# A change to a kernel

A Trainium2 kernel in raw Bass. Each change is traced through the code before it is run; then its result is given, and at the end why.

## The inputs

The reference program's inputs, by name, type and shape:

~~~text
x: float32 [2, 1024, 256]
cond_1024: float32 [2, 256]
L0_cond_router_w: float32 [8, 256]
L0_cond_router_t_w: float32 [8, 256]
L0_cond_router_bias: float32 [8]
L0_cond_sw1: float32 [512, 256]
L0_cond_sw3: float32 [512, 256]
L0_cond_sw2: float32 [256, 512]
L0_cond_rw1: float32 [8, 128, 256]
L0_cond_rw2: float32 [8, 256, 128]
L0_attn_inproj_f: float32 [256, 1024]
L0_attn_conv_w_f: float32 [512, 4]
L0_attn_conv_b_f: float32 [512]
L0_attn_xproj_f: float32 [512, 48]
L0_attn_dt_w_f: float32 [16, 512]
L0_attn_dt_b_f: float32 [512]
L0_attn_Alog_f: float32 [512, 16]
L0_attn_Dp_f: float32 [512]
L0_attn_outproj_f: float32 [512, 256]
L0_attn_inproj_b: float32 [256, 1024]
L0_attn_conv_w_b: float32 [512, 4]
L0_attn_conv_b_b: float32 [512]
L0_attn_xproj_b: float32 [512, 48]
L0_attn_dt_w_b: float32 [16, 512]
L0_attn_dt_b_b: float32 [512]
L0_attn_Alog_b: float32 [512, 16]
L0_attn_Dp_b: float32 [512]
L0_attn_outproj_b: float32 [512, 256]
L0_attn_gate_w: float32 [512, 256]
L0_attn_gate_b: float32 [256]
L0_attn_proj_w: float32 [256, 256]
L0_attn_proj_b: float32 [256]
L0_ffn_phi: float32 [256, 64, 32]
L0_ffn_W: float32 [64, 256, 256]
L0_ffn_b: float32 [64, 256]
~~~

## The kernel

This version passes the check below. Parts that the changes do not touch are left out, as marked.

~~~python
import itertools
from contextlib import ExitStack
import numpy as np
import concourse.bass as bass
from concourse import mybir
F32 = mybir.dt.float32
F32R = mybir.dt.float32r
ALU = mybir.AluOpType
ACT = mybir.ActivationFunctionType
AX_X = mybir.AxisListType.X
P = 128
BATCH, SEQ, DM = 2, 1024, 256
TOKENS = BATCH * SEQ
CT = 512
KC = DM // P
SHARED, EXPERTS, EXPERT_H, TOP_K = 512, 8, 128, 2
SU = SHARED // P
UNITS = SU + EXPERTS
def split_products(nc, out, lhs, rhs, first, last):
    for i, (x, y) in enumerate(((0, 0), (0, 1), (1, 0))):
        mm = nc.tensor.matmul(out, lhs[x], rhs[y], start=first and i == 0, stop=last and i == 2)
    return mm
def wait(eng, semaphore, value):
    if isinstance(value, int) and value <= 0:
        return
    eng.wait_ge(semaphore, value)
def moe_phase(nc, a, cond, ahead):
    with ExitStack() as ctx:
        def sb(name, shape, dtype=F32):
            return ctx.enter_context(nc.sbuf_tensor("moe_" + name, shape, dtype))
        def ps(name, shape):
            return ctx.enter_context(nc.psum_tensor("moe_" + name, shape, F32))
        def sem(name):
            return ctx.enter_context(nc.semaphore("moe_" + name))
# ... lines 35 to 63 left out
        bias = sb("bias", [P, EXPERTS])
# ... lines 65 to 94 left out
        pieces = [flat.rearrange("p (d t c) -> p d t c", d=DC // KC, t=TAPS)
# ... lines 96 to 100 left out
        def _(sp):
            def load_raw(d):
                wait(sp, fold_done, len(pieces) * d)
                sp.dma_start(raw[:], a["inwu"][d]).then_inc(raw_in, 16)
                sp.dma_start(rw1[:].rearrange("p k c -> p (k c)"), a["convw"][d].partition_broadcast(P)).then_inc(raw_in, 16)
            def store_folded(d):
                sp.wait_ge(fold_done, len(pieces) * (d + 1))
                for i, piece in enumerate(pieces):
                    half, c = divmod(i, KC)
                    sp.dma_start(ahead.fold[d][:, half * DC // 2:(half + 1) * DC // 2, c], piece).then_inc(ahead.folded, 16)
            for dst, src in ((temb, a["temb_T"]), (rout_t, a["router_t_T"]), (rout, a["router_T"])):
                sp.dma_start(dst[:], src).then_inc(loaded_router, 16)
            for c in range(NC):
                sp.dma_start(xT[:, :, c * CT:(c + 1) * CT], a["xT"][:, :, c * CT:(c + 1) * CT]).then_inc(loaded_x[c], 16)
            sp.dma_start(bias[:], a["router_bias"].partition_broadcast(P)).then_inc(loaded_tri, 16)
            for dst, src in ((tri, a["tri"]), (ident, a["ident"])):
                sp.dma_start(dst[:], src).then_inc(loaded_tri, 16)
            for i, (dst, src) in enumerate(((sw1, a["sw1T"]), (sw3, a["sw3T"]), (sw2, a["sw2T"]), (rw1, a["rw1T"]),
                                            (rw2, a["rw2T"]))):
# ... lines 120 to 125 stand in the diff
                b, h = divmod(c, CB)
                if c == 2:
# ... lines 128 to 136 stand in the diff
                                 ).then_inc(stored[0][cc], 16)
                    sp.wait_ge(turned_back, KC * c + cc + 1)
                    sp.dma_start(cond[2 * b + 1, :, cc, (CB - 1 - h) * CT:(CB - h) * CT], rev_sb[:, cc, :]
                                 ).then_inc(stored[1][cc], 16)
                if c < 2:
                    store_folded(c)
                if c == 0:
                    load_raw(1)
            for slot in stored[0] + stored[1]:
                sp.wait_ge(slot, 16 * NC)
        @block.tensor
        def _(pe):
            pe.wait_ge(loaded_router, 3 * 16)
            pe.wait_ge(wide_made, 1)
            for b in range(BATCH):
                for k in range(KC):
                    mm = nc.tensor.matmul(t_part[:, b, :], temb_wide[:, k, b, :], rout_t[:, k, :],
                                          start=(k == 0), stop=(k == KC - 1))
            mm.then_inc(t_done, 1)
            for t in range(NT):
                if t % (CT // P) == 0:
                    pe.wait_ge(loaded_x[t * P // CT], 16)
                for k in range(KC):
                    mm = nc.tensor.matmul(logits[:, t, :], xT[:, k, t * P:(t + 1) * P], rout[:, k, :],
                                          start=(k == 0), stop=(k == KC - 1))
            mm.then_inc(logits_done, 1)
            pe.wait_ge(ident_done, 1)
            def chunk(c, first_chunk=False):
                xs = [[x_s[i][:, k, bass.ds(c * CT, CT)] for i in range(2)] for k in range(KC)]
                def hidden(u):
# ... lines 167 to 176 left out
                    for k in range(KC):
                        mm = split_products(nc, value, [w[:, k, u * P:(u + 1) * P] for w in w1_s], xs[k], k == 0, k == KC - 1)
                    mm.then_inc(first_done, 1)
                    if u < SU:
                        for k in range(KC):
                            mm = split_products(nc, factor, [w[:, k, u * P:(u + 1) * P] for w in w3_s], xs[k],
                                                k == 0, k == KC - 1)
                    else:
                        for t in range(CT // P):
                            for i in range(2):
                                gates = comb_s[i][:, t, u - SU:u - SU + 1].to_broadcast([P, P])
                                mm = nc.tensor.matmul(factor[:, t * P:(t + 1) * P], gates, ident_s[:],
                                                      start=(i == 0), stop=(i == 1))
                    mm.then_inc(first_done, 1)
                def project(u):
# ... lines 192 to 194 left out
                    for cc in range(KC):
                        if u == 0:
                            wait(pe, second_read, KC * c)
                        mm = split_products(nc, second[:, cc, :], [w[:, u, cc * P:(cc + 1) * P] for w in w2_s],
                                            [h[:, u % HB, :] for h in hid_s], u == 0, u == UNITS - 1)
                        if u == UNITS - 1:
                            mm.then_inc(second_done, 1)
                        elif cc == KC - 1:
                            mm.then_inc(hid_used, 1)
# ... lines 204 to 213 left out
        def _(act):
            def high(s):
# ... lines 216 to 221 left out
                nc.scalar.activation(part(s, 0), SPLITS[s][0], ACT.Copy).then_inc(high_done, 1)
# ... lines 223 to 225 left out
            nc.scalar.activation(ident_s[:], ident[:], ACT.Copy).then_inc(ident_done, 1)
            act.wait_ge(summed, 1)
            nc.scalar.activation(prob[:], score[:], ACT.Sigmoid).then_inc(probs_done, 1)
            def high_hidden(c, u):
# ... lines 230 to 232 left out
                else:
                    wait(act, second_done, KC * c)
                nc.scalar.activation(hid_s[0][:, u % HB, :], hid[:, u % 2, :], ACT.Copy).then_inc(hid_high, 1)
            def chunk(c, first_chunk=False):
                for u in range(UNITS):
                    act.wait_ge(first_done, 2 * (UNITS * c + u) + 1)
                    act.wait_ge(hid_done, UNITS * c + u + 2)
                    nc.scalar.activation(act_h[:, u % 2, :], first[:, u % 3, 0, :],
                                         ACT.Silu if u < SU else ACT.Gelu).then_inc(act_done, 1)
# ... lines 242 to 246 left out
                for cc in range(KC):
# ... lines 248 to 250 left out
                    nc.scalar.activation(out_sb[:, cc, :], second[:, cc, :], ACT.Copy,
                                         scale=1.0 / (1 + TOP_K)).then_inc(second_read, 1)
# ... lines 253 to 271 left out
        def _(dve):
# ... lines 273 to 309 left out
            def chunk(c):
                wait(dve, first_done, 2 * UNITS * c)
# ... lines 312 to 320 left out
                for u in range(UNITS):
                    dve.wait_ge(first_done, 2 * (UNITS * c + u) + 2)
                    dve.wait_ge(act_done, UNITS * c + u + 1)
                    wait(dve, hid_split, UNITS * c + u - 1)
                    nc.vector.tensor_tensor(hid[:, u % 2, :], act_h[:, u % 2, :], first[:, u % 3, 1, :],
                                            ALU.mult).then_inc(hid_done, 1)
# ... lines 327 to 329 left out
                for cc in range(KC):
                    dve.wait_ge(second_read, KC * c + cc + 1)
                    wait(dve, stored[1][cc], 16 * c)
# ... lines 333 to 336 left out
DIN, NST, DTR, TAPS = 512, 16, 16, 4
DC = DIN // P
GROUPS = 2 * BATCH
HALVES = SEQ // CT
D32 = 32
NG, NJ, NI = P // D32, NST * D32 // P, P // D32
# ... lines 343 to 345 left out
REPS = 5
# ... lines 347 to 349 left out
IWR = 2
# ... lines 351 to 361 left out
def pe_chores(k, p, r):
    n = k + 1
    more, done = n < GROUPS, k > 0
# ... lines 365 to 395 left out
class GateLoads:
    def __init__(self, nc, ctx):
        self.weights = ctx.enter_context(nc.sbuf_tensor("gate_weights", [P, 2 * KC, DM], F32))
        self.bias = ctx.enter_context(nc.sbuf_tensor("gate_bias", [P, KC], F32))
        self.loaded = ctx.enter_context(nc.semaphore("gate_loaded"))
    def load(self, sp, a):
        for dst, name in ((self.weights, "gatew"), (self.bias, "gateb")):
            sp.dma_start(dst[:], a[name]).then_inc(self.loaded, 16)
class FirstLoads:
    def __init__(self, nc, ctx, fold):
        def sb(name, shape):
            return ctx.enter_context(nc.sbuf_tensor("scan_" + name, shape, F32))
        self.fold = fold
        self.inwz = sb("inwz", [P, KC, DIN])
        self.inwf = sb("inwf", [P, IWR, KC, TAPS, P])
        self.xw = sb("xw", [P, 2, DC, XROWS])
        self.dtw = sb("dtw", [DTR + 1, 2, DIN])
# ... lines 413 to 427 stand in the diff
    def load_tokens(self, sp, cond, k):
        sp.dma_start(self.xin[k % 2][:, :, TAPS - 1:], cond[k]).then_inc(self.xin_in[k % 2], 16)
def mamba_phase(nc, a, cond, bc_rows, dd_rows, y_all, ahead):
    with ExitStack() as ctx:
        def sb(name, shape):
            return ctx.enter_context(nc.sbuf_tensor("scan_" + name, shape, F32))
        def ps(name, shape):
# ... lines 435 to 442 stand in the diff
        ident, sel = sb("ident", [P, P]), sb("sel", [P, D32])
        diag = sb("diag", [P, 2, DC, P])
        half_cb = sb("half_cb", [P, 2, DC])
        uc = sb("uc", [P, 2, DC, SEQ])
        sz = sb("sz", [P, SEQ])
        dbl = sb("dbl", [XROWS, SEQ])
        dd = sb("dd", [P, 2, SEQ])
        rep = sb("rep", [P, REPS, 2, SEQ])
        bc = sb("bc", [P, NJ, 2, SEQ])
# ... lines 452 to 457 stand in the diff
        vecs, inwz_in, inwf_in, xin_in = ahead.vecs, ahead.inwz_in, ahead.inwf_in, ahead.xin_in
        consts_in, outw_in, zeroed, halved, neg_done, diag_done = (sem(n) for n in (
            "consts_in", "outw_in", "zeroed", "halved", "neg_done", "diag_done"))
# ... lines 461 to 466 stand in the diff
        rep_in = [sem(f"rep_in{i}") for i in range(REPS)]
        da_done, scan_done, dbu_done = sem("da_done"), sem("scan_done"), sem("dbu_done")
        hc_done, pool_hc_done = sem("hc_done"), sem("pool_hc_done")
        ysum_done, yg_done, yo_stored = sem("ysum_done"), sem("yg_done"), sem("yo_stored")
        USES = bank_uses()
        def ready(eng, *key):
            bank, use = USES[key]
            eng.wait_ge(bank_ready[bank], use)
            return pb[:, bank, :], bank_free[bank]
# ... lines 476 to 481 stand in the diff
        block = ctx.enter_context(nc.Block())
        @block.sync
        def _(sp):
            def store_rows(k):
                freed(sp, *(("x", k, h) for h in range(HALVES)))
                sp.dma_start(bc_rows[k], dbl[BC_LO:BC_LO + 2 * NST, :]).then_inc(bc_out, 16)
            def load_rows(k, j):
                sp.wait_ge(bc_out, 16 * (k + 1))
                if k > 0:
                    end = UPP * (DC * k - 1) + NI * (j + 1)
                    sp.wait_ge(dbu_done, end)
# ... lines 493 to 499 stand in the diff
                sp.dma_start(dd_rows[w % 2], dd[:]).then_inc(dd_out, 16)
            def load_rep(w, i):
                sp.wait_ge(dd_out, 16 * (w + 1))
                e = NI * w + i
                if e >= REPS:
                    old_w, old_i = divmod(e - REPS, NI)
                    last = UPP * old_w + NI * (NJ - 1) + old_i
                    sp.wait_ge(da_done, last + 1)
# ... lines 508 to 514 stand in the diff
                ahead.load_u_weights(sp, q)
            def store_out(k, h):
                freed(sp, *(("o", k, cc, h) for cc in range(KC)))
                sp.dma_start(y_all[k][:, :, h * CT:(h + 1) * CT], yo[:]).then_inc(yo_stored, 16)
            def z_used(k):
                for h in range(HALVES):
                    bank, use = USES["z", k, DC - 1, h]
# ... lines 522 to 539 stand in the diff
                    w = DC * k + p
                    if p == 0 and k > 0:
                        load_rows(k, NJ - 1)
                        store_out(k - 1, 0)
                    nxt = {1: DC * n + IWR, 2: DC * (n + 1)}.get(p, PERIODS)
                    if nxt < PERIODS:
                        load_u_weights(nxt)
                    if p == DC - 1 and n < GROUPS:
                        store_rows(n)
# ... lines 549 to 557 left out
                    if p == 0 and k > 0:
                        store_out(k - 1, 1)
                        sp.dma_start(outw[:], a["outw"][k % 2]).then_inc(outw_in, 16)
# ... lines 561 to 569 left out
                store_out(GROUPS - 1, h)
            sp.wait_ge(yo_stored, 16 * HALVES * GROUPS)
        @block.tensor
        def _(pe):
            def claim(key):
                bank, use = USES[key]
                wait(pe, bank_free[bank], use - 1)
                return pb[:, bank, :], bank_ready[bank]
            def in_proj(k, dc, h, part=None):
# ... lines 579 to 585 stand in the diff
                out = pb[:, bank, :]
                taps = range(TAPS) if part is None else range(TAPS // 2 * part, TAPS // 2 * (part + 1))
                for t in taps:
                    for c in range(KC):
                        mm = nc.tensor.matmul(out, inwf[:, q % IWR, c, t, :], xin[k % 2][:, c, h * CT + t:h * CT + t + CT],
# ... lines 591 to 599 stand in the diff
                mm.then_inc(done, 1)
            def step_size(k, dc, h):
                out, done = claim(("t", k, dc, h))
                freed(pe, *(("x", k, i) for i in range(HALVES)))
                nc.tensor.matmul(out, dtw[:, k % 2, dc * P:(dc + 1) * P], dbl[0:DTR + 1, h * CT:(h + 1) * CT],
                                 start=True, stop=True).then_inc(done, 1)
            def z_gate(k, dc, h):
                out, done = claim(("z", k, dc, h))
                pe.wait_ge(inwz_in, 16 * (k + 1))
                for c in range(KC):
                    mm = nc.tensor.matmul(out, inwz[:, c, dc * P:(dc + 1) * P],
                                          xin[k % 2][:, c, TAPS - 1 + h * CT:TAPS - 1 + (h + 1) * CT],
                                          start=(c == 0), stop=(c == KC - 1))
                mm.then_inc(done, 1)
            def out_proj(k, cc, h):
                out, done = claim(("o", k, cc, h))
                pe.wait_ge(yg_done, DC * (k + 1))
                pe.wait_ge(outw_in, 16 * (k + 1))
                for dc in range(DC):
                    mm = nc.tensor.matmul(out, outw[:, dc, cc * P:(cc + 1) * P], uc[:, k % 2, dc, h * CT:(h + 1) * CT],
                                          start=(dc == 0), stop=(dc == DC - 1))
                mm.then_inc(done, 1)
            def skip(k, dc):
                wait(pe, yg_done, DC * k + dc)
# ... lines 624 to 626 left out
            def add_states(s0):
# ... lines 628 to 630 left out
                        pe.wait_ge(pool_hc_done, by_pool(s + 1))
                    else:
                        pe.wait_ge(hc_done, by_dve(s + 1))
                last = s0 % UPP == UPP - NI
                for h in range(HALVES):
                    for i in range(NI):
                        mm = nc.tensor.matmul(ysum[i * D32:(i + 1) * D32, h, :], sel[:],
                                              hc[:, (s0 + i) % HCR, h * CT:(h + 1) * CT],
                                              start=False, stop=last, tile_position=(0, i * D32))
# ... lines 640 to 648 stand in the diff
                for p in range(DC):
                    for r in range(NJ):
                        for kind, *args in pe_chores(k, p, r):
                            does[kind](*args)
                        add_states(UPP * (DC * k + p) + NI * r)
            for kind, *args in BACK:
                does[kind](*args)
        @block.scalar
        def _(act):
            def conv(k, dc, h):
                x, _ = ready(act, "u", k, dc, h)
                if k >= 2 and dc == 0 and h == 0:
                    for hh in range(HALVES):
                        for cc in range(KC):
                            bank, use = USES["o", k - 2, cc, hh]
                            act.wait_ge(bank_ready[bank], use)
                own = uc[:, k % 2, dc, h * CT:(h + 1) * CT]
                n = HALVES * (DC * k + dc) + h
# ... lines 667 to 672 stand in the diff
                    wait(act, bc_out, 16 * k)
                    nc.scalar.activation(dbl[:, h * CT:(h + 1) * CT], x[0:XROWS, :], ACT.Identity, bias=one_row[:]
                                         ).then_inc(free, 1)
            def step_in(k, dc):
                w = DC * k + dc
                wait(act, dd_out, 16 * w)
                for h in range(HALVES):
                    x, free = ready(act, "t", k, dc, h)
                    nc.scalar.activation(dd[:, 0, h * CT:(h + 1) * CT], x, ACT.Abs).then_inc(soft, 1)
                    nc.scalar.activation(dd[:, 1, h * CT:(h + 1) * CT], x, ACT.Relu).then_inc(free, 1)
            def step_exp(w):
# ... lines 684 to 690 stand in the diff
                x, _ = ready(act, "z", k, dc, h)
                wait(act, yg_done, DC * k + dc)
                nc.scalar.activation(sz[:, h * CT:(h + 1) * CT], x, ACT.Tanh, scale=0.5).then_inc(thz_done, 1)
            def decay(s):
                w, r = divmod(s, UPP)
                i, e = r % NI, NI * w + r % NI
                if r < NI:
                    act.wait_ge(rep_in[e % REPS], 16 * (e // REPS + 1))
# ... lines 699 to 701 left out
                        act.wait_ge(scan_done, old + 1)
                    else:
                        act.wait_ge(hc_done, by_dve(old + 1))
                k, dc = divmod(w, DC)
                nc.scalar.activation(hs[:, s % HSR, :], rep[:, e % REPS, 0, :], ACT.Exp,
                                     scale=neg_a[:, k % 2, NI * dc + i, r // NI:r // NI + 1]).then_inc(da_done, 1)
            def out_rows(k, cc, h):
                n = HALVES * k + h
# ... lines 710 to 722 stand in the diff
            act.wait_ge(neg_done, 2)
            for w in range(PERIODS):
                k, p = divmod(w, DC)
                for r in range(UPP):
                    decay(UPP * w + r)
                    if w + 1 < PERIODS and r == STEP_IN_AT:
                        step_in(*divmod(w + 1, DC))
                    if r == TANH_Z_AT:
# ... lines 731 to 746 left out
        def _(pool):
            def inputs(s):
                w, r = divmod(s, UPP)
                j, e = r // NI, NI * w + r % NI
                if r < NI:
                    pool.wait_ge(rep_in[e % REPS], 16 * (e // REPS + 1))
                if w % DC == 0 and r % NI == 0:
                    pool.wait_ge(bc_in[j], 2 * 16 * (w // DC + 1))
                wait(pool, scan_done, s - DBR + 1)
                nc.gpsimd.tensor_tensor(dbu[:, s % DBR, :], rep[:, e % REPS, 1, :], bc[:, j, 0, :], ALU.mult
                                        ).then_inc(dbu_done, 1)
            def weigh(s):
# ... lines 759 to 783 stand in the diff
                    inputs(s)
# ... lines 785 to 793 stand in the diff
        @block.vector
        def _(dve):
            def conv(k, dc, h):
                n = HALVES * (DC * k + dc) + h
                dve.wait_ge(sig_done, n + 1)
                x, free = ready(dve, "u", k, dc, h)
                own = uc[:, k % 2, dc, h * CT:(h + 1) * CT]
                nc.vector.scalar_tensor_tensor(own, x, vec[:, k % 2, 0, dc:dc + 1], own, ALU.add, ALU.mult
                                               ).then_inc(free, 1)
            def gate_in(k, dc, h):
                dve.wait_ge(thz_done, HALVES * (DC * k + dc) + h + 1)
                x, free = ready(dve, "z", k, dc, h)
                own = sz[:, h * CT:(h + 1) * CT]
                nc.vector.scalar_tensor_tensor(own, own, 1.0, x, ALU.add, ALU.mult).then_inc(free, 1)
            def gate_out(w):
# ... lines 809 to 812 left out
            def scan(s):
                dve.wait_ge(da_done, s + 1)
                dve.wait_ge(dbu_done, s + 1)
                if pool_unit(s):
                    wait(dve, ysum_done, s - HCR + 1)
# ... lines 818 to 820 left out
            def weigh(s):
                w, r = divmod(s, UPP)
                dve.wait_ge(scan_done, s + 1)
                if w % DC == 0:
                    dve.wait_ge(bc_in[r // NI], 2 * 16 * (w // DC + 1))
                wait(dve, ysum_done, s - HCR + 1)
                nc.vector.tensor_tensor(hc[:, s % HCR, :], hs[:, s % HSR, :], bc[:, r // NI, 1, :], ALU.mult
                                        ).then_inc(hc_done, 1)
# ... lines 829 to 837 stand in the diff
                    scan(UPP * w + r)
                    if w > 0 and r == GATE_OUT_AT:
                        gate_out(w - 1)
                    if r == GATE_IN_AT:
                        for h in range(HALVES):
                            gate_in(k, p, h)
                    if (p, r) in CONV_AT and k + 1 < GROUPS:
                        conv(k + 1, *CONV_AT[p, r])
                    if not pool_unit(UPP * w + r):
                        weigh(UPP * w + r)
            gate_out(PERIODS - 1)
def mamba_inputs(i):
    g = {k[8:]: np.asarray(v) for k, v in i.items() if k.startswith("L0_attn_")}
    def both(f):
        return np.stack([f(g, "_f"), f(g, "_b")])
    def by_partition(v):
        return v.reshape(2, DC, P).transpose(2, 0, 1)
    def x_weights(w):
# ... lines 856 to 862 stand in the diff
        "convw": both(lambda g, d: g["conv_w" + d].reshape(DC, P, TAPS).transpose(0, 2, 1).reshape(-1)),
        "xw": both(lambda g, d: x_weights(g["xproj" + d])).transpose(1, 0, 2, 3),
# ... lines 865 to 871 stand in the diff
NCH = NP // CT
MT = SEQ // P
JT = CT // P
XPT = P // SLOTS
FAR = 1.0e30
def mix_phase(nc, a, y_all, x1_rows, x1_stored, kept, gates):
    xt_s, xm_s = kept["xt_s"], kept["xm_s"]
    with ExitStack() as ctx:
        def sb(name, shape):
            return ctx.enter_context(nc.sbuf_tensor("mix_" + name, shape, F32))
        def ps(name, shape):
            return ctx.enter_context(nc.psum_tensor("mix_" + name, shape, F32))
        def sem(name):
            return ctx.enter_context(nc.semaphore("mix_" + name))
# ... lines 886 to 916 left out
        def piece_low(engine, eng, u):
            b, cc = divmod(u, KC)
            eng.wait_ge(xt_high, u + 1)
            engine.tensor_tensor(xt_s[1][:, cc, b, :], xm_t[:, cc, b, :], xt_s[0][:, cc, b, :].bitcast(F32), ALU.subtract
                                 ).then_inc(xt_low, 1)
        def mix(engine, eng, c):
            for k in range(KC):
                eng.wait_ge(gate_done, KC * c + k + 1)
                eng.wait_ge(dif_done, KC * c + k + 1)
                engine.tensor_tensor(dif[:, c, k, :], dif[:, c, k, :], gate[:, c % 2, k, :], ALU.mult
                                        ).then_inc(mul_done, 1)
            for k in range(KC):
                eng.wait_ge(mul_done, KC * c + k + 1)
                if c >= 2:
                    eng.wait_ge(proj_mm, KC * (c - 1))
                engine.tensor_tensor(y[:, c % 2, k, :], dif[:, c, k, :], backward(yb, k, c), ALU.add
                                        ).then_inc(y_done, 1)
        TG = MT // 2
        block = ctx.enter_context(nc.Block())
        @block.sync
        def _(sp):
            for c in range(NC):
# ... lines 939 to 944 left out
                if c == 0:
                    gates.load(sp, a)
                    for dst, name in ((pw, "projw"), (prb, "projb"), (rv, "temb_T"), (kept["ident"], "ident")):
                        sp.dma_start(dst[:], a[name]).then_inc(loaded_c, 16)
# ... lines 949 to 960 left out
        def _(pe):
            def gate_sums(c):
# ... lines 963 to 965 left out
                for cc in range(KC):
                    for k in range(2 * KC):
                        rhs = yf[:, k, c * CT:(c + 1) * CT] if k < KC else backward(yb, k - KC, c)
                        mm = nc.tensor.matmul(pg[:, c % 2, cc, :], gw[:, k, cc * P:(cc + 1) * P], rhs,
                                              start=(k == 0), stop=(k == 2 * KC - 1))
                    mm.then_inc(gate_mm, 1)
            def project(c):
                pe.wait_ge(y_done, KC * (c + 1))
                for cc in range(KC):
                    if c >= 1:
                        pe.wait_ge(res_done, KC * (c - 1) + cc + 1)
                    for k in range(KC):
                        mm = nc.tensor.matmul(pp[:, cc, :], pw[:, k, cc * P:(cc + 1) * P], y[:, c % 2, k, :],
                                              start=(k == 0), stop=(k == KC - 1))
                    mm.then_inc(proj_mm, 1)
            def turn(g):
                b, kind, j = g // (2 * TG), g // TG % 2, g % TG
# ... lines 983 to 988 left out
                for q in range(4):
                    cc, m = q % 2, 2 * j + q // 2
                    src = x1[:, cc, b * SEQ:(b + 1) * SEQ] if kind == 0 else xm_t[:, cc, b, :]
                    mm = nc.tensor.transpose(tr[:, g % 2, q * P:(q + 1) * P], src[:, m * P:(m + 1) * P], kept["ident"][:])
# ... lines 993 to 1008 left out
        def _(act):
# ... lines 1010 to 1027 left out
            def turned_out(g):
                b, kind, j = g // (2 * TG), g // TG % 2, g % TG
# ... lines 1030 to 1172 left out
def ffn_phase(nc, a, x1_rows, kept, out):
    xt_s, xm_s, half_sum, phi, phi_s, ident = (kept[n] for n in ("xt_s", "xm_s", "half_sum", "phi", "phi_s", "ident"))
    loaded_phi, phi_split = kept["loaded_phi"], kept["phi_split"]
    with ExitStack() as ctx:
        def sb(name, shape, dtype=F32):
            return ctx.enter_context(nc.sbuf_tensor("ffn_" + name, shape, dtype))
        def ps(name, shape):
            return ctx.enter_context(nc.psum_tensor("ffn_" + name, shape, F32))
        def sem(name):
            return ctx.enter_context(nc.semaphore("ffn_" + name))
# ... lines 1183 to 1251 left out
        def _(pe):
# ... lines 1253 to 1274 left out
            def gather(c, m, b):
# ... lines 1276 to 1279 left out
                for cc in range(KC):
                    mm = split_products(nc, sl[:, b, cc, :], [x[:, b, m, cc * P:(cc + 1) * P] for x in xm_s],
                                        [w[:, m % 2, :] for w in tanh_s], m == 0, m == MT - 1)
                mm.then_inc(slots_step, 1)
            def turn(c, m, b, first):
                pe.wait_ge(exp_done, 2 * (MT * c + m) + b + 1)
                bank = oy if first and b == 1 else tb
# ... lines 1287 to 1294 left out
                for j in range(JT):
                    mm = nc.tensor.transpose(bank[:, j * P:(j + 1) * P], ex[:, m % 2, b, j * P:(j + 1) * P], ident[:])
# ... lines 1297 to 1301 left out
            def experts(c, j, first):
# ... lines 1303 to 1313 left out
                bank = oy if j % 2 == 0 else tb
                for b in range(BATCH):
                    for k in range(KC):
                        for n in range(XPT):
                            mm = nc.tensor.matmul(bank[n * SLOTS:(n + 1) * SLOTS, b * DM:(b + 1) * DM],
# ... lines 1319 to 1338 left out
        def _(act):
# ... lines 1340 to 1344 left out
            def chunk(c, final=False):
                for m in range(MT):
# ... lines 1347 to 1358 left out
                    for b in range(BATCH):
                        nc.scalar.activation(ex[:, m % 2, b, :], lsb[:, m % 2, b, :], ACT.Exp,
                                             bias=nmax[:, bass.ds(c + 1, 1), m, b],
# ... lines 1362 to 1367 left out
                for cc in range(KC):
                    nc.scalar.activation(slots[:, 0, cc, :], sl[:, 0, cc, :], ACT.Identity, scale=-0.5,
                                         bias=half_sum[:, cc, 0:1]).then_inc(sl_act, 1)
                if not final:
                    act.wait_ge(loaded_phi, 16 * (c + 2))
                    act.wait_ge(l_done, BATCH * MT * (c + 1))
                    nc.scalar.activation(phi_s[0][:], phi[:], ACT.Copy).then_inc(phi_high, 1)
# ... lines 1375 to 1384 left out
        def _(dve):
# ... lines 1386 to 1390 left out
            def turn_out(c, m, first):
                dve.wait_ge(et_turned, 2 * (MT * c + m) + 2)
                wait(dve, out_done, MT * (c - 1) + m + 1)
                bank = oy if first else tb
                nc.vector.tensor_copy(et[:, 1, :, m * P:(m + 1) * P], bank[:].rearrange("p (j s) -> p j s", j=JT)
                                      ).then_inc(et_dve, 1)
            def add_output(c, m, last=False):
                dve.wait_ge(out_done, MT * c + m + 1)
                dve.wait_ge(alpha_done, MT * c + m + 1)
                bank = (oy, tb)[m % 2] if last else oy
# ... lines 1401 to 1404 left out
            def chunk(c, first=False, final=False):
                for m in range(MT):
# ... lines 1407 to 1416 left out
                    wait(dve, split_done, 2 * t)
# ... lines 1418 to 1422 left out
                    wait(dve, slots_step, 2 * (t - 1))
# ... lines 1424 to 1430 left out
                wait(dve, y_mm, JT * c)
# ... lines 1432 to 1442 left out
                for j in range(JT):
                    dve.wait_ge(y_mm, JT * c + j + 1)
                    bank = oy if j % 2 == 0 else tb
# ... lines 1446 to 1460 left out
            for m in range(MT):
# ... lines 1462 to 1464 left out
                for b in range(BATCH):
                    last = nc.vector.scalar_tensor_tensor(xres[:, m % 2, b, :], acc[:, m, b, :], rden[:, m, b:b + 1],
                                                          xres[:, m % 2, b, :], ALU.mult, ALU.add)
                last.then_inc(res_done, 1)
def ffn_inputs(i):
    g = {k: np.asarray(v) for k, v in i.items()}
    w = g["L0_ffn_W"].reshape(NP // P, XPT, KC, P, DM).transpose(0, 3, 1, 2, 4)
    b = g["L0_ffn_b"].reshape(NP // P, XPT, 1, DM)
    return {
        "phi": rows(g["L0_ffn_phi"].reshape(DM, NP)), "ew": np.ascontiguousarray(w),
        "ebias": np.broadcast_to(b, (NP // P, XPT, SLOTS, DM)).reshape(NP // P, P, DM).transpose(1, 0, 2),
# ... lines 1476 to 1482 stand in the diff
def rows(w, k=P):
    w = np.asarray(w)
    return np.ascontiguousarray(w.reshape(w.shape[0] // k, k, -1).transpose(1, 0, 2))
def moe_inputs(i):
    g = {k: np.asarray(v) for k, v in i.items()}
    return {
        "xT": rows(g["x"].reshape(TOKENS, DM).T), "temb_T": rows(g["cond_1024"].T),
        "router_T": rows(g["L0_cond_router_w"].T), "router_t_T": rows(g["L0_cond_router_t_w"].T),
# ... lines 1491 to 1495 left out
def mix_and_ffn(nc, a, y_all, x1_rows, out, gates):
    with ExitStack() as ctx:
        kept = {name: ctx.enter_context(nc.sbuf_tensor(name, shape, F32)) for name, shape in (
# ... lines 1499 to 1502 left out
        for name, shape in (("xt_s", [P, KC, BATCH, SEQ]), ("xm_s", [P, BATCH, MT, DM]), ("phi_s", [P, KC, CT])):
            kept[name] = [ctx.enter_context(nc.sbuf_tensor(f"{name}{i}", shape, F32R)) for i in range(2)]
        for name in ("loaded_phi", "phi_split"):
            kept[name] = ctx.enter_context(nc.semaphore(name))
# ... lines 1507 to 1509 left out
def build(nc, a, out):
    cond = nc.dram_tensor("cond", [GROUPS, P, KC, SEQ], F32).ap()
    bc_rows = nc.dram_tensor("bc_rows", [GROUPS, 2 * NST, SEQ], F32).ap()
    dd_rows = nc.dram_tensor("dd_rows", [2, P, 2, SEQ], F32).ap()
    fold = nc.dram_tensor("fold", [2, P, DC, KC, TAPS, P], F32).ap()
    y_all = nc.dram_tensor("y_all", [GROUPS, P, KC, SEQ], F32).ap()
    x1_rows = nc.dram_tensor("x1_rows", [P, BATCH, MT, DM], F32).ap()
    with ExitStack() as outer:
        with ExitStack() as ctx:
            ahead = FirstLoads(nc, ctx, fold)
# ... lines 1520 to 1534 left out
~~~

## The check

Each version is built for the chip and then run in the instruction-level simulator with its race detector on. The run must end, and the outputs must be finite and agree with the reference within bounds. A version can fail by a data race, a semaphore race, a deadlock, NaN or inf, wrong values, a read of memory that it has not written, or a refusal by the build. The simulator fills memory that was never written with NaN and refuses most reads of bytes that still belong to an earlier tile.

## Change 1, to the kernel above

~~~diff
--- before.py
+++ after.py
@@ -120,6 +120,7 @@
                 sp.dma_start(dst[:], src).then_inc(loaded_w[i], 16)
             ahead.load_vectors(sp, a)
             ahead.load_z_weights(sp, a, 0)
+            ahead.load_raw_weights(sp, a)
             sp.wait_ge(split_done, len(SPLITS))
             load_raw(0)
             for c in range(NC):
@@ -128,9 +129,6 @@
                     for cc in range(KC):
                         sp.wait_ge(stored[0][cc], 2 * 16)
                     ahead.load_tokens(sp, cond, 0)
-                    sp.wait_ge(ahead.folded, 2 * len(pieces) * 16)
-                    for q in range(IWR):
-                        ahead.load_u_weights(sp, q)
                 for cc in range(KC):
                     sp.wait_ge(second_read, KC * c + cc + 1)
                     sp.dma_start(cond[2 * b, :, cc, h * CT:(h + 1) * CT], out_sb[:, cc, :]
@@ -413,15 +411,19 @@
         self.vec = sb("vec", [P, 2, 2, DC])
         self.neg_a = sb("neg_a", [P, 2, DC * NI, NJ])
         self.one_row = sb("one_row", [XROWS, 1])
+        self.taps = sb("taps", [P, DC, TAPS])
         self.xin = [sb("xin0", [P, KC, TAPS - 1 + SEQ])]
         self.vecs, self.inwz_in, self.folded = (ctx.enter_context(nc.semaphore("scan_" + n)) for n in ("vecs", "inwz_in", "folded"))
         self.inwf_in = [ctx.enter_context(nc.semaphore(f"scan_inwf_in{i}")) for i in range(IWR)]
         self.xin_in = [ctx.enter_context(nc.semaphore(f"scan_xin_in{i}")) for i in range(2)]
     def load_vectors(self, sp, a):
-        for dst, name in ((self.vec, "vecs"), (self.neg_a, "alog"), (self.one_row, "one_row"), (self.xw, "xw"), (self.dtw, "dtw")):
+        for dst, name in ((self.vec, "vecs"), (self.neg_a, "alog"), (self.one_row, "one_row"), (self.xw, "xw"), (self.dtw, "dtw"),
+                          (self.taps, "taps")):
             sp.dma_start(dst[:], a[name]).then_inc(self.vecs, 16)
     def load_z_weights(self, sp, a, k):
         sp.dma_start(self.inwz[:], a["inwz"][k % 2]).then_inc(self.inwz_in, 16)
+    def load_raw_weights(self, sp, a):
+        sp.dma_start(self.inwf[:, 0].rearrange("p k d c -> p k (d c)"), a["inwu"][0]).then_inc(self.inwf_in[0], 16)
     def load_u_weights(self, sp, q):
         k, dc = divmod(q, DC)
         sp.dma_start(self.inwf[:, q % IWR], self.fold[k % 2][:, dc]).then_inc(self.inwf_in[q % IWR], 16)
@@ -435,8 +437,8 @@
             return ctx.enter_context(nc.psum_tensor("scan_" + name, shape, F32))
         def sem(name):
             return ctx.enter_context(nc.semaphore("scan_" + name))
-        inwz, inwf, xw, dtw, vec, neg_a, one_row = (ahead.inwz, ahead.inwf, ahead.xw, ahead.dtw, ahead.vec, ahead.neg_a,
-                                                    ahead.one_row)
+        inwz, inwf, xw, dtw, vec, neg_a, one_row, taps = (ahead.inwz, ahead.inwf, ahead.xw, ahead.dtw, ahead.vec, ahead.neg_a,
+                                                          ahead.one_row, ahead.taps)
         ahead.xin.append(sb("xin1", [P, KC, TAPS - 1 + SEQ]))
         xin = ahead.xin
         outw = sb("outw", [P, DC, DM])
@@ -452,6 +454,7 @@
         dbu = sb("dbu", [P, DBR, SEQ])
         hc = sb("hc", [P, HCR, SEQ])
         yo = sb("yo", [P, KC, CT])
+        u0 = hc[:].rearrange("p s t -> p (s t)")[:, 0:DC * (TAPS + SEQ)].rearrange("p (d t) -> p d t", d=DC)
         ysum = ps("ysum", [P, HALVES, CT])
         hs = ps("hs", [P, HSR, SEQ])
         pb = ps("pb", [P, 2, CT])
@@ -461,6 +464,7 @@
         bank_ready = [sem(f"bank_ready{i}") for i in range(2)]
         bank_free = [sem(f"bank_free{i}") for i in range(2)]
         th_done, sig_done, thz_done = sem("th_done"), sem("sig_done"), sem("thz_done")
+        u0_done, conv0, uc0_done = sem("u0_done"), sem("conv0"), sem("uc0_done")
         bc_out = sem("bc_out")
         bc_in = [sem(f"bc_in{j}") for j in range(NJ)]
         soft, delta_done, du_done, dd_out = sem("soft"), sem("delta_done"), sem("du_done"), sem("dd_out")
@@ -476,6 +480,22 @@
         def freed(eng, *keys):
             for bank in range(2):
                 wait(eng, bank_free[bank], max((USES[key][1] for key in keys if USES[key][0] == bank), default=0))
+        def u_weights_at(q):
+            return 16 * (q // IWR - q % IWR)
+        def wait_uc(eng, k, dcs):
+            if k == 0:
+                eng.wait_ge(uc0_done, dcs[-1] + 1)
+            else:
+                freed(eng, *(("u", k, dc, h) for dc in dcs for h in range(HALVES)))
+        def step_add(engine, eng, w):
+            eng.wait_ge(soft, (HALVES + 2) * (w + 1))
+            freed(eng, *(("t", *divmod(w, DC), h) for h in range(HALVES)))
+            engine.tensor_tensor(dd[:, 0, :], dd[:, 0, :], dd[:, 1, :], ALU.add).then_inc(delta_done, 1)
+        def step_du(engine, eng, w):
+            k, dc = divmod(w, DC)
+            eng.wait_ge(delta_done, w + 1)
+            wait_uc(eng, k, [dc])
+            engine.tensor_tensor(dd[:, 1, :], dd[:, 0, :], uc[:, k % 2, dc, :], ALU.mult).then_inc(du_done, 1)
         def wait_hc(eng, s):
             wait(eng, hc_done, by_dve(s))
             wait(eng, pool_hc_done, by_pool(s))
@@ -493,7 +513,7 @@
                     wait_hc(sp, end)
                 for i in range(2):
                     src = bc_rows[k][i * NST + NG * j:i * NST + NG * (j + 1), :]
-                    sp.dma_start(bc[:, j, i, :], src.unsqueeze(1).to_broadcast([NG, D32, SEQ])).then_inc(bc_in[j], 16)
+                    sp.dma_start(bc[:, j, i, :], src.unsqueeze(0).to_broadcast([D32, NG, SEQ])).then_inc(bc_in[j], 16)
             def store_step(w):
                 sp.wait_ge(delta_done, w + 1)
                 sp.wait_ge(du_done, w + 1)
@@ -508,7 +528,7 @@
                     sp.wait_ge(dbu_done, last + 1)
                 src = dd_rows[w % 2][i * D32:(i + 1) * D32].rearrange("d k t -> d (k t)")
                 sp.dma_start(rep[:, e % REPS].rearrange("p k t -> p (k t)"),
-                             src.unsqueeze(0).to_broadcast([NG, D32, 2 * SEQ])).then_inc(rep_in[e % REPS], 16)
+                             src.unsqueeze(1).to_broadcast([D32, NG, 2 * SEQ])).then_inc(rep_in[e % REPS], 16)
             def load_u_weights(q):
                 bank, use = USES["u", *divmod(q - IWR, DC), HALVES - 1]
                 sp.wait_ge(bank_ready[bank], use)
@@ -522,18 +542,19 @@
                     sp.wait_ge(bank_ready[bank], use)
             for dst, name in ((ident, "ident"), (sel, "sel")):
                 sp.dma_start(dst[:], a[name]).then_inc(consts_in, 16)
-            sp.dma_start(outw[:], a["outw"][0]).then_inc(outw_in, 16)
-            for q in range(IWR, DC):
-                load_u_weights(q)
-            ahead.load_tokens(sp, cond, 1)
-            for q in range(DC, DC + IWR):
-                load_u_weights(q)
             store_rows(0)
-            for j in range(NJ):
-                load_rows(0, j)
+            load_rows(0, 0)
             store_step(0)
             for i in range(NI):
                 load_rep(0, i)
+            for j in range(1, NJ):
+                load_rows(0, j)
+            sp.dma_start(outw[:], a["outw"][0]).then_inc(outw_in, 16)
+            ahead.load_tokens(sp, cond, 1)
+            bank, use = USES["u", 0, DC - 1, HALVES - 1]
+            sp.wait_ge(bank_ready[bank], use)
+            for q in range(DC, DC + IWR):
+                ahead.load_u_weights(sp, q)
             for k in range(GROUPS):
                 n = k + 1
                 for p in range(DC):
@@ -579,7 +600,7 @@
                 q = DC * k + dc
                 if part in (None, 0):
                     out, _ = claim(("u", k, dc, h))
-                    pe.wait_ge(inwf_in[q % IWR], 16 * (q // IWR + 1))
+                    pe.wait_ge(inwf_in[q % IWR], u_weights_at(q))
                     pe.wait_ge(xin_in[k % 2], 16 * (k // 2 + 1))
                     pe.wait_ge(zeroed, 2)
                 bank = USES["u", k, dc, h][0]
@@ -591,9 +612,15 @@
                                               start=(t == 0 and c == 0), stop=(t == TAPS - 1 and c == KC - 1))
                 if part in (None, 1):
                     mm.then_inc(bank_ready[bank], 1)
+            def first_in_proj(dc, h):
+                out, done = claim(("u", 0, dc, h))
+                for c in range(KC):
+                    mm = nc.tensor.matmul(out, inwf[:, 0, c, dc, :], xin[0][:, c, TAPS - 1 + h * CT:TAPS - 1 + (h + 1) * CT],
+                                          start=(c == 0), stop=(c == KC - 1))
+                mm.then_inc(done, 1)
             def x_proj(k, h):
                 out, done = claim(("x", k, h))
-                freed(pe, *(("u", k, dc, h) for dc in range(DC)))
+                wait_uc(pe, k, range(DC))
                 for dc in range(DC):
                     mm = nc.tensor.matmul(out[0:XROWS, :], xw[:, k % 2, dc, :], uc[:, k % 2, dc, h * CT:(h + 1) * CT],
                                           start=(dc == 0), stop=(dc == DC - 1))
@@ -640,9 +667,14 @@
                         if h == HALVES - 1:
                             mm.then_inc(ysum_done, 1)
             does = {"u": in_proj, "x": x_proj, "t": step_size, "z": z_gate, "o": out_proj, "skip": skip}
-            pe.wait_ge(vecs, 5 * 16)
+            pe.wait_ge(vecs, 6 * 16)
+            pe.wait_ge(inwf_in[0], 16)
+            pe.wait_ge(xin_in[0], 16)
             for kind, *args in FRONT:
-                does[kind](*args)
+                if kind == "u":
+                    first_in_proj(*args[1:])
+                else:
+                    does[kind](*args)
             pe.wait_ge(consts_in, 2 * 16)
             pe.wait_ge(diag_done, 2 * DC)
             for k in range(GROUPS):
@@ -667,6 +699,14 @@
                 nc.scalar.activation(own, x, ACT.Tanh, scale=0.5, bias=half_cb[:, k % 2, dc:dc + 1]).then_inc(th_done, 1)
                 act.wait_ge(th_done, n + 1)
                 nc.scalar.activation(own, own, ACT.Copy, scale=0.5, bias=0.5).then_inc(sig_done, 1)
+            def first_conv(dc, h):
+                x, free = ready(act, "u", 0, dc, h)
+                nc.scalar.activation(u0[:, dc, TAPS - 1 + h * CT:TAPS - 1 + (h + 1) * CT], x, ACT.Copy).then_inc(u0_done, 1)
+                nc.scalar.activation(uc[:, 0, dc, h * CT:(h + 1) * CT], x, ACT.Identity, scale=taps[:, dc, TAPS - 1:TAPS],
+                                     bias=vec[:, 0, 0, dc:dc + 1]).then_inc(free, 1)
+            def first_silu(dc):
+                act.wait_ge(conv0, (TAPS - 1) * (dc + 1))
+                nc.scalar.activation(uc[:, 0, dc, :], uc[:, 0, dc, :], ACT.Silu).then_inc(uc0_done, 1)
             def copy_rows(k):
                 for h in range(HALVES):
                     x, free = ready(act, "x", k, h)
@@ -684,7 +724,8 @@
                 act.wait_ge(soft, (HALVES + 2) * w + HALVES)
                 nc.scalar.activation(dd[:, 0, :], dd[:, 0, :], ACT.Exp, scale=-1.0).then_inc(soft, 1)
             def step_ln(w):
-                nc.scalar.preload_act_table_set("natural_log_exp_and_others")
+                if w > 0:
+                    nc.scalar.preload_act_table_set("natural_log_exp_and_others")
                 act.wait_ge(soft, (HALVES + 2) * w + HALVES + 1)
                 nc.scalar.activation(dd[:, 0, :], dd[:, 0, :], ACT.Ln, bias=1.0).then_inc(soft, 1)
             def gate_tanh(k, dc, h):
@@ -710,13 +751,17 @@
                 wait(act, yo_stored, 16 * n)
                 x, free = ready(act, "o", k, cc, h)
                 nc.scalar.activation(yo[:, cc, :], x, ACT.Copy, scale=0.5).then_inc(free, 1)
-            act.wait_ge(vecs, 5 * 16)
+            act.wait_ge(vecs, 6 * 16)
             nc.scalar.activation(neg_a[:], neg_a[:], ACT.Exp).then_inc(neg_done, 1)
             act.wait_ge(halved, 1)
             for dc in range(DC):
                 for h in range(HALVES):
-                    conv(0, dc, h)
+                    first_conv(dc, h)
+                if dc > 0:
+                    first_silu(dc - 1)
+            first_silu(DC - 1)
             copy_rows(0)
+            nc.scalar.preload_act_table_set("natural_log_exp_and_others")
             step_in(0, 0)
             step_exp(0)
             step_ln(0)
@@ -759,25 +804,14 @@
                 pool.wait_ge(scan_done, s + 1)
                 nc.gpsimd.tensor_tensor(hc[:, s % HCR, :], hc[:, s % HCR, :], bc[:, s % UPP // NI, 1, :], ALU.mult
                                         ).then_inc(pool_hc_done, 1)
-            def step_add(w):
-                pool.wait_ge(soft, (HALVES + 2) * (w + 1))
-                freed(pool, *(("t", *divmod(w, DC), h) for h in range(HALVES)))
-                nc.gpsimd.tensor_tensor(dd[:, 0, :], dd[:, 0, :], dd[:, 1, :], ALU.add).then_inc(delta_done, 1)
-            def step_du(w):
-                k, dc = divmod(w, DC)
-                pool.wait_ge(delta_done, w + 1)
-                freed(pool, *(("u", k, dc, h) for h in range(HALVES)))
-                nc.gpsimd.tensor_tensor(dd[:, 1, :], dd[:, 0, :], uc[:, k % 2, dc, :], ALU.mult).then_inc(du_done, 1)
             nc.gpsimd.memset(ahead.xin[0][:, :, 0:TAPS - 1], 0.0).then_inc(zeroed, 1)
             nc.gpsimd.memset(xin[1][:, :, 0:TAPS - 1], 0.0).then_inc(zeroed, 1)
             pool.wait_ge(consts_in, 2 * 16)
-            pool.wait_ge(vecs, 5 * 16)
+            pool.wait_ge(vecs, 6 * 16)
             for d in range(2):
                 for dc in range(DC):
                     nc.gpsimd.tensor_scalar(diag[:, d, dc, :], ident[:], vec[:, d, 1, dc:dc + 1], None, ALU.mult
                                             ).then_inc(diag_done, 1)
-            step_add(0)
-            step_du(0)
             for w in range(PERIODS):
                 for r in range(UPP):
                     s = UPP * w + r
@@ -785,9 +819,9 @@
                     if s >= POOL_LAG and pool_unit(s - POOL_LAG):
                         weigh(s - POOL_LAG)
                     if w + 1 < PERIODS and r == ADD_AT:
-                        step_add(w + 1)
+                        step_add(nc.gpsimd, pool, w + 1)
                     if w + 1 < PERIODS and r == DU_AT:
-                        step_du(w + 1)
+                        step_du(nc.gpsimd, pool, w + 1)
             for s in range(UNITS_ALL - POOL_LAG, UNITS_ALL):
                 if pool_unit(s):
                     weigh(s)
@@ -829,9 +863,16 @@
             nc.vector.tensor_scalar(half_cb[:], vec[:, :, 0, :], 0.5, None, ALU.mult).then_inc(halved, 1)
             dve.wait_ge(neg_done, 1)
             nc.vector.tensor_scalar(neg_a[:], neg_a[:], -1.0, None, ALU.mult).then_inc(neg_done, 1)
+            nc.vector.memset(u0[:, :, 0:TAPS - 1], 0.0).then_inc(u0_done, 1)
             for dc in range(DC):
-                for h in range(HALVES):
-                    conv(0, dc, h)
+                dve.wait_ge(u0_done, HALVES * (dc + 1) + 1)
+                freed(dve, *(("u", 0, dc, h) for h in range(HALVES)))
+                for t in range(TAPS - 1):
+                    wait(dve, conv0, (TAPS - 1) * dc + t)
+                    nc.vector.scalar_tensor_tensor(uc[:, 0, dc, :], u0[:, dc, t:t + SEQ], taps[:, dc, t:t + 1],
+                                                   uc[:, 0, dc, :], ALU.mult, ALU.add).then_inc(conv0, 1)
+            step_add(nc.vector, dve, 0)
+            step_du(nc.vector, dve, 0)
             for w in range(PERIODS):
                 k, p = divmod(w, DC)
                 for r in range(UPP):
@@ -856,7 +897,7 @@
         wide = np.zeros((DIN, XROWS), np.float32)
         wide[:, :DTR], wide[:, BC_LO:] = w[:, :DTR], w[:, DTR:]
         return rows(wide)
-    alog = both(lambda g, d: g["Alog" + d].reshape(DC, NI, D32, NJ, NG).transpose(4, 2, 0, 1, 3).reshape(P, DC * NI, NJ))
+    alog = both(lambda g, d: g["Alog" + d].reshape(DC, NI, D32, NJ, NG).transpose(2, 4, 0, 1, 3).reshape(P, DC * NI, NJ))
     inw = both(lambda g, d: rows(g["inproj" + d]))
     return {
         "inwu": inw[:, :, :, :DIN], "inwz": inw[:, :, :, DIN:],
@@ -865,7 +906,7 @@
         "dtw": both(lambda g, d: np.concatenate([g["dt_w" + d], g["dt_b" + d][None]])).transpose(1, 0, 2),
         "outw": both(lambda g, d: rows(g["outproj" + d])),
         "vecs": np.stack([by_partition(both(lambda g, d: g[n + d])) for n in ("conv_b", "Dp")], axis=2),
-        "alog": alog.transpose(1, 0, 2, 3),
+        "alog": alog.transpose(1, 0, 2, 3), "taps": rows(g["conv_w_f"]),
     }
 NEXP, SLOTS = 64, 32
 NP = NEXP * SLOTS
@@ -1476,7 +1517,7 @@
     }
 CONST = {
     "ident": np.eye(P, dtype=np.float32),
-    "sel": np.tile(np.eye(D32, dtype=np.float32), (P // D32, 1)),
+    "sel": np.repeat(np.eye(D32, dtype=np.float32), P // D32, axis=0),
     "one_row": np.eye(XROWS, dtype=np.float32)[:, DTR:DTR + 1],
     "tri": np.broadcast_to(np.tril(np.ones((EXPERTS, EXPERTS), np.float32), -1)[None], (P, EXPERTS, EXPERTS)),
 }
~~~

### Trace

1. Hunks in the diff's order.
   - moe SP: adds `load_raw_weights`, which sends raw `inwu[0]` into `inwf[:, 0]` on `inwf_in[0]`. At `c == 2` it drops the `folded` wait and the loads of q = 0, 1.
   - `FirstLoads`: adds `taps`; `vecs` rises from 5 to 6 DMAs.
   - mamba declarations: add `u0` as a view of `hc`, the semaphores `u0_done`, `conv0`, `uc0_done`, and the helpers `u_weights_at`, `wait_uc`, `step_add`, `step_du`.
   - SP: swaps the broadcast axes of `bc` and `rep`, and reorders the front loads.
   - PE: adds `first_in_proj` and changes the `inwf_in` and `x_proj` waits.
   - ACT: `first_conv` and `first_silu` replace `conv(0, ...)`; the table preload moves.
   - Pool: loses the first step_add and step_du.
   - DVE: adds a memset, the tap chain and the first step; loses `conv(0, ...)`.
   - Inputs: `alog` and `sel` change layout, and `taps` is added.

2. Raw weights. `inwf[:, 0]` is [P, KC, TAPS, P], and folding "(d c)" gives [P, 2, 512], the shape of `inwu[0]`. `first_in_proj` reads `inwf[:, 0, c, dc, :]`, which is block dc because TAPS = DC = 4. PE waits `inwf_in[0]` ≥ 16 and `xin_in[0]` ≥ 16. It skips `zeroed`, and reads columns from TAPS-1 up, which the memset does not write. This closes.

3. Later weights. Does `16 * (q // IWR - q % IWR)` count the loads? Slot 0: the raw load brings 16, q = 4 gives 32, q = 6 gives 48. Slot 1: q = 5 is its first load at 16, q = 7 gives 32, and the last, q = 15, gives 16·(7-1) = 96, the sixth load. The counts agree.

4. Layout swap. `src.unsqueeze(0).to_broadcast([D32, NG, SEQ])` puts state g of channel d on partition 4d+g. `rep` with `unsqueeze(1)` uses the same order. `alog` transposed (2, 4, 0, 1, 3) has D32 before NG, and `np.repeat(eye, 4)` gives partition p a one at column p // 4. All four sides agree.

5. Tap arithmetic. `taps` is `rows(conv_w_f)`, [128, DC, TAPS]. ACT puts tap 3 times x plus the bias into `uc`. DVE adds taps 0 to 2 from `u0[:, dc, t:t + SEQ]`, where `u0` holds three zeros and then x. Then comes Silu. Causality and bias are right. The tap chain waits `conv0` ≥ 3·dc + t before each op, so its same-engine read-after-write is ordered. `first_silu(dc)` waits 3·(dc+1), and `wait_uc` waits `uc0_done`.

6. `u0` in `hc`. The slice needs 4·1028 = 4112 elements, so HCR must be at least 5; its line is left out. Later DVE writes of `hc` follow `step_add`, which waits on `soft`; ACT raises `soft` only after `first_silu(3)`, which waits `conv0` ≥ 12. Reuse is ordered.

7. `u0_done` has two incrementers: one DVE memset and eight ACT copies. For dc = 0 DVE waits for 3. ACT can issue dc = 0 and dc = 1 before `first_silu(0)` holds it, so three ACT copies could make 3 without the memset having completed. The memset precedes the wait in DVE's program, but the Trainium skill's Vector page says such order does not by itself make a read-after-write safe. This remains a possible semaphore race.

8. `folded`. `store_folded(1)` writes `fold[1]`, and `ahead.load_u_weights(sp, 4)` reads `fold[1][:, 0]`. The removed line `sp.wait_ge(ahead.folded, 2 * len(pieces) * 16)` was the printed wait between them. The printed SP path from there to the q = 4 load waits `stored`, `bc_out`, `dd_out`, `bank_ready` and others, none of them raised by the fold DMAs. The skill's DMA page says that one queue does not order a read behind an earlier write. By timing, two moe chunks pass between the two. A wait elsewhere on left-out lines cannot be excluded, so this is a probable race.

9. Counters of the removed `conv(0, ...)`. In the old code ACT and DVE ran it eight times, raising `th_done` and `sig_done` to 8. Who raises them now? `first_conv` raises `u0_done` and `free`; `first_silu` raises `uc0_done`. Neither touches `th_done` or `sig_done`.
   The unchanged ACT `conv` still has `n = HALVES * (DC * k + dc) + h`, then Tanh with `.then_inc(th_done, 1)`, then `act.wait_ge(th_done, n + 1)`. The first call is for k = 1. With dc = 0 and h = 0, n = 8: the Tanh raises `th_done` from 0 to 1, and ACT waits for 9.
   Only ACT's own later conv calls raise `th_done`, and they sit behind this wait, so ACT stops.

10. Does an offset rescue it? The printed `n` line on ACT is not in a hunk, nor is the DVE line `dve.wait_ge(sig_done, n + 1)`, which also asks for 9 at (1, 0, 0). The last conv, k = 3, dc = 3, h = 1, has n = 31 and asks for 32. Three groups supply 24 increments in all, so the total falls short on every schedule. Whatever order `CONV_AT` gives, any first conv of group 1 asks for at least 9 against 1.

11. How it spreads. With ACT held, `da_done` stops, DVE stops in its own `conv` on `dve.wait_ge(sig_done, n + 1)`, pool stops on `scan_done`, PE on `hc_done`, and SP on `da_done` in `load_rep`. The run cannot end.

12. Remaining places. `vecs` at 6·16 matches six DMAs. The `bank_free` counts for u stay at one per half, for group 0 from ACT. `step_add(0)` and `step_du(0)` run on DVE before its unit loop, and Pool takes w ≥ 1, so `delta_done` keeps its order. `preload_act_table_set` now precedes `step_in(0, 0)` and is skipped only for w = 0 in `step_ln`. These close.

13. Weighing. The missing eight increments of `th_done` and `sig_done` stop group 1's convolution on every schedule, by printed lines alone. The lost `folded` wait is met earlier in time and could be reported first as a data race, and `u0_done` could be flagged too, but both depend on unseen ordering or on how same-engine order is counted. The forecast is a hang, with a data race as the main alternative.

Verdict before the run: it deadlocks (chance of passing: 4 in 100).

### Result

The version failed with a semaphore race.

~~~text
SemaphoreRace: Activation (I-3458) increments semaphore 156:scan_u0_done from 3 to 4 and is not ordered after DVE (I-5403)'s wait for it >= 3, which can be met by DVE (I-5400) (incremented it to 1) and also by this update: on hardware the wait may pass after either.
~~~

## Trying a fix

Step 7 found this fault: I-5400 is the memset that lifts `scan_u0_done` to 1, I-3458 an ACT copy, I-5403 DVE's wait for 3. A repair needs a separate semaphore per incrementing engine. Steps 9 and 10's hang and step 8's likely race are mended too.

~~~diff
--- before.py
+++ after.py
@@ -143,4 +143,5 @@
             for slot in stored[0] + stored[1]:
                 sp.wait_ge(slot, 16 * NC)
+            sp.wait_ge(ahead.folded, 2 * len(pieces) * 16)
         @block.tensor
         def _(pe):
@@ -465,5 +466,5 @@
         bank_free = [sem(f"bank_free{i}") for i in range(2)]
         th_done, sig_done, thz_done = sem("th_done"), sem("sig_done"), sem("thz_done")
-        u0_done, conv0, uc0_done = sem("u0_done"), sem("conv0"), sem("uc0_done")
+        u0_done, u0_zeroed, conv0, uc0_done = sem("u0_done"), sem("u0_zeroed"), sem("conv0"), sem("uc0_done")
         bc_out = sem("bc_out")
         bc_in = [sem(f"bc_in{j}") for j in range(NJ)]
@@ -698,5 +699,5 @@
                 n = HALVES * (DC * k + dc) + h
                 nc.scalar.activation(own, x, ACT.Tanh, scale=0.5, bias=half_cb[:, k % 2, dc:dc + 1]).then_inc(th_done, 1)
-                act.wait_ge(th_done, n + 1)
+                act.wait_ge(th_done, n + 1 - HALVES * DC)
                 nc.scalar.activation(own, own, ACT.Copy, scale=0.5, bias=0.5).then_inc(sig_done, 1)
             def first_conv(dc, h):
@@ -830,5 +831,5 @@
             def conv(k, dc, h):
                 n = HALVES * (DC * k + dc) + h
-                dve.wait_ge(sig_done, n + 1)
+                dve.wait_ge(sig_done, n + 1 - HALVES * DC)
                 x, free = ready(dve, "u", k, dc, h)
                 own = uc[:, k % 2, dc, h * CT:(h + 1) * CT]
@@ -864,7 +865,8 @@
             dve.wait_ge(neg_done, 1)
             nc.vector.tensor_scalar(neg_a[:], neg_a[:], -1.0, None, ALU.mult).then_inc(neg_done, 1)
-            nc.vector.memset(u0[:, :, 0:TAPS - 1], 0.0).then_inc(u0_done, 1)
+            nc.vector.memset(u0[:, :, 0:TAPS - 1], 0.0).then_inc(u0_zeroed, 1)
+            dve.wait_ge(u0_zeroed, 1)
             for dc in range(DC):
-                dve.wait_ge(u0_done, HALVES * (dc + 1) + 1)
+                dve.wait_ge(u0_done, HALVES * (dc + 1))
                 freed(dve, *(("u", 0, dc, h) for h in range(HALVES)))
                 for t in range(TAPS - 1):
~~~

`u0_done` is then raised by ACT alone, in order, and the memset has its own wait. The first conv of group 1 asks `th_done` and `sig_done` for 1, the last for 24, which matches the supply. SP sees all fold stores land before it leaves the first phase. One semaphore is added. The main risk is a left-out wait that still counts the old increments, or another fault hidden behind these; a pass is likely. Chance of passing: 80 in 100.

The patched version passed the check.

The pass confirms that the race on `u0_done` is gone and that the run ends; the patched version was not run on a chip. The memset's semaphore and the two lowered conv counts cure their faults. The added `folded` wait may be more order than a chip needs; the failed run ended at the race on `u0_done`, so it does not show whether step 8's race was there. The sentence "A repair needs a separate semaphore per incrementing engine" was too strict: holding ACT's copies behind the memset's increment would also have removed the race.

## Why change 1 failed

For a wait for at least a count, an increment that it did not count is safe when it is ordered after the wait, or after the increments that the wait counted. The reported ACT copy is ordered after neither DVE's wait nor the memset. Before the change, DVE's first conv waited on `sig_done`, which ACT alone raises, in order.

The second fault, which no run showed, has a plainer rule: a wait must not ask for more than the remaining producers can supply. The change moved the first eight increments of `th_done` and `sig_done` away and left the counts as they were.

On a chip the memset also comes first on DVE, but only waits are printed between it and the tap op that reads its columns, and the Trainium skill's VectorE page says such order does not make a read-after-write safe. The memset is tiny and issued early, so stale zeros look improbable. Harm is possible, not run.

The trace in hindsight. Step 13 went wrong. Step 7 had the exact fault, yet step 13 set it aside as depending "on how same-engine order is counted". DVE issue order does not constrain ACT's third copy. No printed wait holds that copy behind the memset or DVE's wait: `halved` is raised before the memset, and `bank_ready` by PE. So the ambiguity does not depend on the schedule, and it occurs before any group 1 `conv`.

Steps 9 and 10 stand by arithmetic: 9 asked against 1 raised, and 24 in all against 32. The hang lies later; the patched version lacks it through `n + 1 - HALVES * DC`.

Step 8's "probable race" stays open. Within one queue a read is not ordered after an earlier write, and no printed wait of the changed version counts the fold stores. On a chip the waits for the `cond` stores issued after them likely order the fold, since the DMA page that step 8 names also says that a semaphore increment lands only after every earlier write from that engine. The patched version waits on `folded`, so its pass does not settle the point.

To carry over. When a change lets two engines increment one semaphore and waits for their sum, count how far each engine can run ahead before it blocks. If the increments are equal, as here, and one engine can go past its own share of the sum, with that increment ordered neither after the wait nor after the increments that the wait counted, the wait is a race, and it is met ahead of any later hang.
